# A change to a kernel

A Trainium2 kernel in raw Bass. Each change is traced through the code before it is run; then its result is given, and at the end why.

## The inputs

From the reference program:

~~~python
kernel_name = 'mk_xattn_ffn_d1_seqx_r4_3297f5'
~~~

The reference program's inputs, by name, type and shape:

~~~text
x: float32 [32, 256, 256]
ctx_1024: float32 [32, 77, 256]
L0_xattn_Wq: float32 [256, 256]
L0_xattn_bq: float32 [256]
L0_xattn_Wk: float32 [256, 256]
L0_xattn_bk: float32 [256]
L0_xattn_Wv: float32 [256, 256]
L0_xattn_bv: float32 [256]
L0_xattn_Wo: float32 [256, 256]
L0_xattn_bo: float32 [256]
L0_ffn_w1_w: float32 [1024, 256]
L0_ffn_w1_s: float32 [1024]
L0_ffn_w2_w: float32 [1024, 256]
L0_ffn_w2_s: float32 [1024]
L0_ffn_h1_w: float32 [1024, 1024]
L0_ffn_h1_s: float32 [1024]
L0_ffn_h2_w: float32 [1024, 1024]
L0_ffn_h2_s: float32 [1024]
L0_ffn_w3_w: float32 [256, 1024]
L0_ffn_w3_s: float32 [256]
~~~

## The kernel

This version passes the check below. Parts that the changes do not touch are left out, as marked.

~~~python
from contextlib import ExitStack
import concourse.bass as bass
from concourse import mybir
F32 = mybir.dt.float32
F32R = mybir.dt.float32r
I32 = mybir.dt.int32
ALU = mybir.AluOpType
ACT = mybir.ActivationFunctionType
AX_X = mybir.AxisListType.X
P = 128
B, TQ, TK, D = 32, 256, 77, 256
H = 8
HD = D // H
HID = 1024
TILE = 512
NB = TILE // TQ
NT = B // NB
NQ = TILE // P
KD = D // P
KH = HID // P
HG = H // 4
G2 = 2 * TK
def column_of(head):
    return 2 * (head % 4) + head // 4
SCALE = float(HD) ** -0.5
EPS = 1e-5
MASKED = -3.0e38
CHUNK = 2048
STAGES = 7
ORDER = [
    ("L1", 0), ("L1", 1), ("KV", 0), ("L1", 2), ("Q", 0), ("L1", 3), ("S", 0),
    ("L1", 4), ("MASK", 0), ("L1", 5), ("MAX", 0), ("S", 1), ("L1", 6), ("SUB", 0), ("L1", 7), ("L1E", 0),
# ... lines 33 to 39 left out
FFN = ("L1", "L1E", "L2", "L3", "L4")
NEXT = ("LN1S", "LN1A", "CTX")
def steps(ffn, att, nxt):
    return [(s, n) for s, n in ORDER if (ffn if s in FFN else nxt if s in NEXT else att)]
FIRST = [
    ("KV", 0), ("T1", 0), ("ROUND", 0), ("Q", 0), ("ROUND", 1), ("CHECK", 0), ("CHECK", 1), ("ROUND", 2),
    ("S", 0), ("MASK", 0), ("MAX", 0), ("S", 1), ("SUB", 0), ("EXP", 0), ("MASK", 1), ("MAX", 1), ("SOFT", 0),
    ("SUB", 1), ("ROUND", 3), ("EXP", 1), ("PT", 0), ("CHECK", 2), ("ROUND", 4), ("PT", 1), ("SOFT", 1),
    ("CHECK", 3), ("ROUND", 5), ("PV", 0), ("PT", 2), ("CHECK", 4), ("ROUND", 6), ("PT", 3), ("CHECK", 5), ("PV", 1),
    ("CHECK", 6), ("ROUND", 7), ("CHECK", 7), ("O", 0),
    ("ROUND", 8), ("CHECK", 8), ("ROUND", 9), ("CHECK", 9), ("ROUND", 10), ("CHECK", 10), ("COUNT", 0),
    ("LN2S", 0), ("LN2A", 0), ("LN1S", 0), ("T2", 0), ("LN1A", 0), ("CTX", 0),
]
def build_kernel(nc, x, x_t, ctx_t, w_att, vectors, w1, w2, h1, h2, w3, out):
    x_tiles = x.rearrange("(t p j) d -> t p j d", j=NQ, p=P)
    out_tiles = out.rearrange("(t p j) d -> t p j d", j=NQ, p=P)
    ctx_tiles = ctx_t.rearrange("t p k c -> t p (k c)")
    with ExitStack() as es:
        def sem(name):
            return es.enter_context(nc.semaphore(name))
        slab_bytes = 211936
        es.enter_context(nc.sbuf_tensor("slab", [P, slab_bytes // 4], F32))
        base = nc.sbuf_base - slab_bytes
        top = [base]
        def put(name, shape, dt=F32, at=None):
            n = 4
            for s in shape[1:]:
                n *= s
            if at is None:
                at = top[0]
                top[0] += (n + 31) // 32 * 32
                assert top[0] <= base + slab_bytes, (name, top[0] - base)
            return nc.alloc_sbuf_tensor_at(name, shape, dt, offset=at), at
        w1_sb, _ = put("w1_sb", [P, KD, HID], F32R)
        w2_sb, _ = put("w2_sb", [P, KD, HID], F32R)
        h1_sb, _ = put("h1_sb", [P, KH, HID], F32R)
        h2_sb, _ = put("h2_sb", [P, KH, HID], F32R)
        w3_sb, _ = put("w3_sb", [P, KH, D], F32R)
        a_hi, a_hi_at = put("a_hi", [P, KH, TILE], F32R)
        a_lo, a_lo_at = put("a_lo", [P, KH, TILE], F32R)
        b_hi, b_hi_at = put("b_hi", [P, KH, TILE], F32R)
        b_lo, b_lo_at = put("b_lo", [P, KH, TILE], F32R)
        a_f32, _ = put("a_f32", [P, KH, TILE], at=a_lo_at)
        b_f32, _ = put("b_f32", [P, KH, TILE], at=b_lo_at)
        ln1_rows, _ = put("ln1_rows", [P, 2, TILE], at=b_lo_at)
        q_t, _ = put("q_t", [P, HG, TILE], at=b_lo_at + 4096)
        ctx_sb, _ = put("ctx_sb", [P, KD, NB * TK], at=b_lo_at + 8192)
        stage = [put(f"stage{i}", [P, CHUNK], at=[a_hi_at, a_lo_at, b_hi_at][i // 2] + 8192 * (i % 2))[0]
                 for i in range(STAGES - 1)]
        ln2_hi, ln2_at = put("ln2_hi", [P, KD, TILE], F32R)
        ln2_lo, _ = put("ln2_lo", [P, KD, TILE], F32R)
        attn_t, _ = put("attn_t", [TK, H, TQ], at=ln2_at)
        w_att_sb, _ = put("w_att_sb", [P, 4, KD, D])
        wq_sb, wk_sb, wv_sb, wo_sb = (w_att_sb[:, i] for i in range(4))
        x_in, _ = put("x_in", [P, NQ, D])
        xln, _ = put("xln", [P, NQ, D])
        ln1_t, _ = put("ln1_t", [P, KD, TILE])
        x1_keep, keep_at = put("x1_keep", [P, NQ, D])
        out_sb, _ = put("out_sb", [P, NQ, D])
        stage.append(put("stage6", [P, CHUNK], at=keep_at)[0])
        k_t, _ = put("k_t", [P, HG, NB * TK])
        v_sb, _ = put("v_sb", [TK, NB, D])
        probs, probs_at = put("probs", [P, NQ, H * TK])
        heads_t, _ = put("heads_t", [P, KD, TILE], at=probs_at)
        x1, _ = put("x1", [P, NQ, D], at=probs_at + 2 * H * TK * 4)
        ring = [put(f"ring{i}", [P, P])[0] for i in range(2)]
        id32, _ = put("id32", [P, P])
        mask, _ = put("mask", [P, TK])
        n_small = 4 * KH + 2 * KD
        vec, _ = put("vec", [P, n_small + 3 * D])
        s1_sb, s2_sb, h1s_sb, h2s_sb = (vec[:, KH * i:KH * (i + 1)] for i in range(4))
        bq_sb, bk_sb = (vec[:, 4 * KH + KD * i:4 * KH + KD * (i + 1)] for i in range(2))
        bo_sb, bv_sb, s3_sb = (vec[:, n_small + D * i:n_small + D * (i + 1)] for i in range(3))
        mx, _ = put("mx", [P, NQ, H])
        total, _ = put("total", [P, NQ, H])
        rtotal, _ = put("rtotal", [P, NQ, H])
# ... lines 116 to 119 left out
        ln1_stat, _ = put("ln1_stat", [P, 2, NQ])
        spare, _ = put("spare", [P, 1])
        warm, _ = put("warm", [P, 1])
        eps, _ = put("eps", [P, NQ])
        minus_half, _ = put("minus_half", [P, NQ])
        inexact, _ = put("inexact", [P, 11])
        inexact_row, _ = put("inexact_row", [P, 1])
        ones, _ = put("ones", [P, 1])
        flag, _ = put("flag", [1, 1], I32)
        rows_dram = nc.dram_tensor("ln1_rows_dram", (2, TILE), F32, kind="Internal").ap()
        fb = es.enter_context(nc.psum_tensor("ffn_banks", [P, 4, 512], F32))
        ab = es.enter_context(nc.psum_tensor("att_banks", [P, 4, 512], F32))
        x_loaded, ctx_loaded, stored = sem("x_loaded"), sem("ctx_loaded"), sem("stored")
        att_w_loaded, vec_loaded = sem("att_w_loaded"), sem("vec_loaded")
        staged = [sem(f"staged{i}") for i in range(STAGES)]
        ring_loaded = [sem("ring_loaded0"), sem("ring_loaded1")]
        ring_used = sem("ring_used")
        const_set, id_ready = sem("const_set"), sem("id_ready")
        dve_consts = sem("dve_consts")
        rounded, checked, row_summed = sem("rounded"), sem("checked"), sem("row_summed")
        flag_summed, flag_ready = sem("flag_summed"), sem("flag_ready")
        ln_stats = [sem("ln1_stats"), sem("ln2_stats")]
        ln_mv = [sem("ln1_mv"), sem("ln2_mv")]
        ln_veps = [sem("ln1_veps"), sem("ln2_veps")]
        ln_rstd = [sem("ln1_rstd"), sem("ln2_rstd")]
        ln_ready = [sem("ln1_ready"), sem("ln2_ready")]
        xt_loaded, rows_written, rows_loaded = sem("xt_loaded"), sem("rows_written"), sem("rows_loaded")
# ... lines 147 to 152 left out
        pt_ready, pt_act_done, pt_dve_done = sem("pt_ready"), sem("pt_act_done"), sem("pt_dve_done")
        pv_ready, heads_done, o_ready = sem("pv_ready"), sem("heads_done"), sem("o_ready")
        x_biased, x1_done, x1_kept = sem("x_biased"), sem("x1_done"), sem("x1_kept")
        t2_ready, ln2hi_done, ln2t_done = sem("t2_ready"), sem("ln2hi_done"), sem("ln2t_done")
# ... lines 157 to 159 left out
        l3_ready, gelu3_done, h3_done = sem("l3_ready"), sem("gelu3_done"), sem("h3_done")
        l4_ready, out_scaled, out_ready = sem("l4_ready"), sem("out_scaled"), sem("out_ready")
        pieces = []
        for dram, kept, cols in ((w1, w1_sb, HID), (w2, w2_sb, HID), (h1, h1_sb, HID), (h2, h2_sb, HID), (w3, w3_sb, D)):
            k_piece = CHUNK // cols
            for k in range(0, dram.shape[1], k_piece):
                pieces.append((dram[:, k:k + k_piece].rearrange("p k n -> p (k n)"),
                               kept[:, k:k + k_piece].rearrange("p k n -> p (k n)")))
        NP = len(pieces)
        def general_chunks(step, n):
            if step == "L1":
                return [w[:, k, n * P:(n + 1) * P] for w in (w1, w2) for k in range(KD)]
            if step in ("L2", "L3"):
                w = h1 if step == "L2" else h2
                return [w[:, k, n * P:(n + 1) * P] for k in range(KH)]
            if step == "L4":
                return [w3[:, k, c * P:(c + 1) * P] for _ in range(2) for c in range(KD) for k in range(KH)]
            return []
        CHUNKS = sum(len(general_chunks(s, n)) for s, n in ORDER if s in FFN)
        chunk_base = {}
        at = 0
# ... lines 181 to 185 left out
        def whole_program(eng, one_pass):
            with eng.Fori(0, NT - 2) as f:
                one_pass(f, f + 1, True)
            one_pass(NT - 2, NT - 1, False)
            one_pass(NT - 1, None, False)
        @block.sync
        def _(sp):
            def load_x(t):
                src = x_tiles[t] if isinstance(t, int) else x_tiles[bass.ds(t, 1)].rearrange("a p j d -> (a p) j d")
                sp.dma_start(x_in[:], src).then_inc(x_loaded, 16)
            def load_xt(t):
                src = x_t[t] if isinstance(t, int) else x_t[bass.ds(t, 1)].rearrange("a p k q -> (a p) k q")
                sp.dma_start(ln1_t[:], src).then_inc(xt_loaded, 16)
            def write_rows(t):
                sp.wait_ge(ln_rstd[0], 2 * t + 2)
                sp.dma_start(rows_dram.rearrange("s (p j) -> p s j", p=P), ln1_stat[:]).then_inc(rows_written, 16)
            def load_rows(t):
                sp.wait_ge(rows_written, 16 * (t + 1))
                src = rows_dram.rearrange("s q -> (s q)").unsqueeze(0).broadcast_to([P, 2 * TILE])
                sp.dma_start(ln1_rows[:].rearrange("p s q -> p (s q)"), src).then_inc(rows_loaded, 16)
            def load_ctx(t):
                src = ctx_tiles[t] if isinstance(t, int) else ctx_tiles[bass.ds(t, 1)].rearrange("a p c -> (a p) c")
                sp.dma_start(ctx_sb[:].rearrange("p k c -> p (k c)"), src).then_inc(ctx_loaded, 16)
            def load_piece(c):
                if c >= STAGES:
                    sp.wait_ge(checked, c - STAGES + 1)
                sp.dma_start(stage[c % STAGES][:], pieces[c][0]).then_inc(staged[c % STAGES], 16)
            def one_pass(f, a, nxt, general):
                for step, n in steps(True, a is not None, nxt) if f is not None else FIRST:
                    if step in FFN and general:
                        for i, src in enumerate(general_chunks(step, n)):
                            c = chunk_base[step, n] + i
                            sp.wait_ge(ring_used, CHUNKS * f + c + 1)
                            sp.dma_start(ring[c % 2][:], src).then_inc(ring_loaded[c % 2], 16)
                    if step == "CHECK" and n + STAGES < NP:
                        load_piece(n + STAGES)
                    if step == "O" and nxt:
                        if f is None:
                            sp.wait_ge(v_ready, a + 1)
                        sp.wait_ge(x1_done, a + 1)
                        load_x(a + 1)
                        load_xt(a + 1)
                    if step == "LN1S" and nxt:
                        write_rows(a + 1)
                    if step == "CTX":
                        if f is None:
                            load_rows(a + 1)
                        else:
                            sp.wait_ge(l3_ready, KH * f + KH)
                            load_rows(a + 1)
                            load_ctx(a + 1)
                    if step == "O" and f is None:
                        load_ctx(a + 1)
                    if step == "L4" and n == 1:
                        sp.wait_ge(out_ready, 2 * f + 4)
                        dst = out_tiles[f] if isinstance(f, int) else out_tiles[bass.ds(f, 1)].rearrange("a p j d -> (a p) j d")
                        sp.dma_start(dst, out_sb[:]).then_inc(stored, 16)
            load_x(0)
            load_ctx(0)
            sp.dma_start(vec[:], vectors).then_inc(vec_loaded, 16)
            sp.dma_start(w_att_sb[:], w_att).then_inc(att_w_loaded, 16)
            for c in range(STAGES):
                load_piece(c)
            one_pass(None, 0, True, False)
            sp.wait_ge(flag_ready, 1)
            count = sp.value_load(flag[0:1, 0:1], min_val=0, max_val=1 << 23)
            with sp.If(count > 0):
                whole_program(sp, lambda f, a, nxt: one_pass(f, a, nxt, True))
            with sp.Else():
                whole_program(sp, lambda f, a, nxt: one_pass(f, a, nxt, False))
            sp.wait_ge(stored, 16 * (NT + 1))
        @block.tensor
        def _(pe):
            def product(psum, w_sb, rows, hi, lo, ready, base_n, w_is_moving=False):
                for k in range(rows):
                    if ready is not None:
                        pe.wait_ge(ready, base_n + k + 1)
                    for part, x_ap in enumerate((hi(k), lo(k))):
                        left, right = (x_ap, w_sb(k)) if w_is_moving else (w_sb(k), x_ap)
                        mm = nc.tensor.matmul(psum, left, right, start=(k == 0 and part == 0),
                                              stop=(k == rows - 1 and part == 1))
                return mm
            def product_general(psum, c, f, rows, hi, lo, ready, base_n, w_is_moving=False):
                for k in range(rows):
                    if ready is not None:
                        pe.wait_ge(ready, base_n + k + 1)
                    pe.wait_ge(ring_loaded[(c + k) % 2], (16 * (CHUNKS // 2)) * f + 16 * ((c + k) // 2 + 1))
                    for part, x_ap in enumerate((hi(k).bitcast(F32), lo(k).bitcast(F32))):
                        w_ap = ring[(c + k) % 2][:]
                        left, right = (x_ap, w_ap) if w_is_moving else (w_ap, x_ap)
                        mm = nc.tensor.matmul(psum, left, right, start=(k == 0 and part == 0),
                                              stop=(k == rows - 1 and part == 1))
                    mm.then_inc(ring_used, 1)
                return mm
            def signal(sem_, general):
                if general:
                    nc.tensor.drain().then_inc(sem_, 1)
            def transpose_ln2(a):
                pe.wait_ge(ln_ready[1], a + 1)
                for k in range(KD):
                    for j in range(NQ):
                        mm = nc.tensor.transpose(ab[:, k, j * P:(j + 1) * P], xln[:, j, k * P:(k + 1) * P], id32[:])
                mm.then_inc(t2_ready, 1)
            def one_pass(f, a, nxt, general):
                for step, n in steps(True, a is not None, nxt) if f is not None else FIRST:
                    c0 = chunk_base.get((step, n))
# ... lines 292 to 348 left out
                    if step == "KV":
                        pe.wait_ge(ctx_loaded, 16 * (a + 1))
                        for m in range(HG):
                            for k in range(KD):
                                mm = nc.tensor.matmul(ab[:, 2, m * NB * TK:(m + 1) * NB * TK], wk_sb[:, k, m * P:(m + 1) * P],
                                                      ctx_sb[:, k, :], start=(k == 0), stop=(k == KD - 1))
                        mm.then_inc(k_ready, 1)
                        for b in range(NB):
                            for k in range(KD):
                                mm = nc.tensor.matmul(ab[0:TK, 3, b * D:(b + 1) * D], ctx_sb[:, k, b * TK:(b + 1) * TK],
                                                      wv_sb[:, k, :], start=(k == 0), stop=(k == KD - 1))
                        mm.then_inc(v_ready, 1)
                    if step == "Q":
                        pe.wait_ge(ln1t_done, a + 1)
                        for m in range(HG):
                            for k in range(KD):
                                mm = nc.tensor.matmul(ab[:, m, :], wq_sb[:, k, m * P:(m + 1) * P], ln1_t[:, k, :],
                                                      start=(k == 0), stop=(k == KD - 1))
                        mm.then_inc(q_ready, 1)
                    if step == "S":
                        if n == 0:
# ... lines 370 to 395 left out
                    if step == "PV":
                        pe.wait_ge(pt_act_done, NQ * a + 2 * n + 2)
                        pe.wait_ge(pt_dve_done, NQ * a + 2 * n + 2)
                        bank = (2, 0)[n]
                        for g in range(HG):
                            for h in range(4):
                                mm = nc.tensor.matmul(ab[HD * h:HD * (h + 1), bank, g * TQ:(g + 1) * TQ],
                                                      v_sb[:, n, (4 * g + h) * HD:(4 * g + h + 1) * HD],
                                                      attn_t[:, 4 * g + h, :], start=True, stop=True)
                        mm.then_inc(pv_ready, 1)
                    if step == "O":
                        pe.wait_ge(heads_done, NB * a + NB)
                        for j in range(NQ):
                            for k in range(KD):
                                mm = nc.tensor.matmul(ab[:, 2 + j // 2, (j % 2) * D:(j % 2 + 1) * D],
                                                      heads_t[:, k, j * P:(j + 1) * P], wo_sb[:, k, :],
                                                      start=(k == 0), stop=(k == KD - 1))
                        mm.then_inc(o_ready, 1)
                    if step == "T2" and f is not None:
                        transpose_ln2(a)
            pe.wait_ge(id_ready, 1)
            pe.wait_ge(att_w_loaded, 16)
            one_pass(None, 0, True, False)
            pe.wait_ge(row_summed, 1)
            nc.tensor.matmul(fb[0:1, 0, 0:1], inexact_row[:], ones[:], start=True, stop=True).then_inc(flag_summed, 1)
            pe.wait_ge(flag_ready, 1)
            count = pe.value_load(flag[0:1, 0:1], min_val=0, max_val=1 << 23)
            with pe.If(count > 0):
                transpose_ln2(0)
                whole_program(pe, lambda f, a, nxt: one_pass(f, a, nxt, True))
            with pe.Else():
                transpose_ln2(0)
                whole_program(pe, lambda f, a, nxt: one_pass(f, a, nxt, False))
        @block.scalar
        def _(act):
            def one_pass(f, a, nxt):
                for step, n in steps(True, a is not None, nxt) if f is not None else FIRST:
                    if step == "ROUND":
                        act.wait_ge(staged[n % STAGES], 16 * (n // STAGES + 1))
                        nc.scalar.copy(pieces[n][1], stage[n % STAGES][:]).then_inc(rounded, 1)
                    if step == "L1":
                        act.wait_ge(gate_ready, KH * f + n + 1)
                        nc.scalar.activation(a_f32[:, n, :], fb[:, 2 * (n % 2), :], ACT.Silu,
                                             scale=s1_sb[:, n:n + 1]).then_inc(silu_done, 1)
                    if step == "L1" and n == 0:
                        act.wait_ge(x1_done, f + 1)
                        act.wait_ge(out_ready, 2 * f + 2)
                        nc.scalar.copy(x1_keep[:], x1[:]).then_inc(x1_kept, 1)
                    if (step == "L1" and n > 0) or step == "L1E":
                        m = n - 1 if step == "L1" else KH - 1
                        act.wait_ge(up_used, KH * f + m + 1)
                        nc.scalar.copy(a_hi[:, m, :], a_f32[:, m, :]).then_inc(h1_hi_done, 1)
                    if step in ("L2", "L3"):
                        f32, hi, scale, ready, done = ((b_f32, b_hi, h1s_sb, l2_ready, gelu2_done) if step == "L2"
# ... lines 450 to 468 left out
                    if step == "S":
# ... lines 470 to 472 left out
                        nc.scalar.copy(probs[:, 2 * n:2 * n + 2, :].rearrange("p j (h x) -> p j h x", h=4),
                                       ab[:, :, 0:2 * G2].rearrange("p h (j x) -> p j h x", j=2)).then_inc(s_copied, 1)
                    if step == "EXP":
                        act.wait_ge(shifted, NB * a + n + 1)
                        nc.scalar.activation(probs[:, 2 * n:2 * n + 2, :], probs[:, 2 * n:2 * n + 2, :],
                                             ACT.Exp, scale=SCALE).then_inc(exp_done, 1)
                    if step == "PT":
                        act.wait_ge(pt_ready, NQ * a + n + 1)
                        q0 = (n % 2) * P
                        pair = (2, 0, 0, 2)[n]
                        nc.scalar.copy(attn_t[:, 0:4, q0:q0 + P],
                                       ab[0:TK, pair, :].rearrange("p (h q) -> p h q", h=4)).then_inc(pt_act_done, 1)
                        if f is None:
                            nc.scalar.copy(attn_t[:, 4:8, q0:q0 + P],
                                           ab[0:TK, pair + 1, :].rearrange("p (h q) -> p h q", h=4)).then_inc(pt_dve_done, 1)
                    if step == "PV":
                        act.wait_ge(pv_ready, NB * a + n + 1)
                        nc.scalar.copy(heads_t[:].rearrange("p g (j b q) -> p b g j q", j=NQ, b=NB)[:, n],
                                       ab[:, (2, 0)[n], :].rearrange("p (g q j) -> p g j q", g=HG, j=NQ)).then_inc(heads_done, 1)
                    if step == "T2":
                        act.wait_ge(t2_ready, a + 1)
                        nc.scalar.copy(ln2_hi[:], ab[:, 0:2, :]).then_inc(ln2hi_done, 1)
            act.wait_ge(dve_consts, 1)
            nc.scalar.activation(warm[:], eps[:, 0:1], ACT.Exp)
            act.wait_ge(vec_loaded, 16)
            one_pass(None, 0, True)
            whole_program(act, one_pass)
        @block.vector
        def _(dve):
            def ln_stats_of(src, i, a):
                for j in range(NQ):
                    op = nc.vector.bn_stats(st[i][:, j, :], src[:, j, :])
                op.then_inc(ln_stats[i], 1)
                dve.wait_ge(ln_stats[i], a + 1)
                nc.vector.memset(spare[:], 0.0)
                for j in range(NQ):
                    op = nc.vector.bn_aggr(mv[i][:, j, :], st[i][:, j, :])
                op.then_inc(ln_mv[i], 1)
            def ln_apply(src, i, a):
                dve.wait_ge(ln_rstd[i], 2 if i == 0 else a + 1)
                scale = ln1_stat[:, 1, :] if i == 0 else rstd2
                for j in range(NQ):
                    op = nc.vector.tensor_scalar(xln[:, j, :], src[:, j, :], mv[i][:, j, 0:1], scale[:, j:j + 1],
                                                 ALU.subtract, ALU.mult)
                op.then_inc(ln_ready[i], 1)
            def ln1_apply_transposed(a):
                def row(i):
                    return ln1_rows[:, i:i + 1, :].broadcast_to([P, KD, TILE])
                dve.wait_ge(xt_loaded, 16 * (a + 1))
                dve.wait_ge(rows_loaded, 16 * (a + 1))
                nc.vector.tensor_tensor(ln1_t[:], ln1_t[:], row(0), ALU.subtract).then_inc(centered, 1)
                dve.wait_ge(centered, a)
                nc.vector.tensor_tensor(ln1_t[:], ln1_t[:], row(1), ALU.mult).then_inc(ln1t_done, 1)
            def heads_of(n):
                return probs[:, 2 * n:2 * n + 2, :].rearrange("p j (h c) -> p (j h) c", h=H)
            def per_head(t, n):
                return t[:, 2 * n:2 * n + 2, :].rearrange("p j h -> p (j h)")
            def over_keys(t, n):
                return per_head(t, n).unsqueeze(2).broadcast_to([P, 2 * H, TK])
            def one_pass(f, a, nxt):
                for step, n in steps(True, a is not None, nxt) if f is not None else FIRST:
                    if step == "COUNT":
                        dve.wait_ge(checked, NP)
                        nc.vector.tensor_reduce(inexact_row[:], inexact[:], AX_X, ALU.add).then_inc(row_summed, 1)
                        dve.wait_ge(flag_summed, 1)
                        nc.vector.tensor_copy(flag[:], fb[0:1, 0, 0:1]).then_inc(flag_ready, 1)
                    if step == "CHECK":
                        dve.wait_ge(rounded, n + 1)
                        nc.vector.scalar_tensor_tensor(out=stage[n % STAGES][:], in0=stage[n % STAGES][:], scalar=1.0,
                                                       in1=pieces[n][1].bitcast(F32), op0=ALU.mult, op1=ALU.not_equal,
                                                       accum_out=inexact[:, n:n + 1]).then_inc(checked, 1)
                    if step == "L1":
                        dve.wait_ge(up_ready, KH * f + n + 1)
                        dve.wait_ge(silu_done, KH * f + n + 1)
                        nc.vector.scalar_tensor_tensor(out=a_f32[:, n, :], in0=fb[:, 2 * (n % 2) + 1, :], scalar=s2_sb[:, n:n + 1],
                                                       in1=a_f32[:, n, :], op0=ALU.mult, op1=ALU.mult).then_inc(up_used, 1)
                    if (step == "L1" and n > 0) or step == "L1E":
                        m = n - 1 if step == "L1" else KH - 1
# ... lines 551 to 574 left out
                    if step == "MAX":
                        dve.wait_ge(masked, NB * a + n + 1)
                        nc.vector.tensor_reduce(per_head(mx, n), heads_of(n), AX_X, ALU.max).then_inc(max_done, 1)
                    if step == "SUB":
                        dve.wait_ge(max_done, NB * a + n + 1)
                        nc.vector.tensor_tensor(heads_of(n), heads_of(n), over_keys(mx, n), ALU.subtract).then_inc(shifted, 1)
                    if step == "SOFT":
                        dve.wait_ge(exp_done, NB * a + n + 1)
                        nc.vector.tensor_reduce(per_head(total, n), heads_of(n), AX_X, ALU.add).then_inc(sum_done, 1)
                        dve.wait_ge(sum_done, NB * a + n + 1)
                        nc.vector.reciprocal(per_head(rtotal, n), per_head(total, n)).then_inc(rsum_done, 1)
                        dve.wait_ge(rsum_done, NB * a + n + 1)
                        nc.vector.tensor_tensor(heads_of(n), heads_of(n), over_keys(rtotal, n), ALU.mult).then_inc(probs_ready, 1)
                    if step == "PT" and f is not None:
                        dve.wait_ge(pt_ready, NQ * a + n + 1)
                        q0 = (n % 2) * P
                        nc.vector.tensor_copy(attn_t[:, 4:8, q0:q0 + P],
                                              ab[0:TK, (2, 0, 0, 2)[n] + 1, :].rearrange("p (h q) -> p h q", h=4))\
                            .then_inc(pt_dve_done, 1)
                    if step == "O":
                        dve.wait_ge(o_ready, a + 1)
# ... lines 596 to 605 left out
                    if step == "T2":
                        dve.wait_ge(ln2hi_done, a + 1)
                        nc.vector.tensor_tensor(ln2_lo[:], ab[:, 0:2, :], ln2_hi[:].bitcast(F32), ALU.subtract).then_inc(ln2t_done, 1)
                    if step == "LN1S":
                        dve.wait_ge(x_loaded, 16 * (a + 2))
# ... lines 611 to 615 left out
            nc.vector.memset(minus_half[:], -0.5).then_inc(dve_consts, 1)
            nc.vector.memset(flag[:], 0).then_inc(ring_used, 2)
            nc.vector.memset(spare[:], 0.0).then_inc(xt_loaded, 16)
            nc.vector.memset(inexact[:], 0.0).then_inc(rows_loaded, 16)
            nc.vector.memset(inexact_row[:], 0.0).then_inc(stored, 16)
            dve.wait_ge(x_loaded, 16)
            ln_stats_of(x_in, 0, 0)
            ln_apply(x_in, 0, 0)
            dve.wait_ge(vec_loaded, 16)
            dve.wait_ge(out_ready, 2)
            one_pass(None, 0, True)
            whole_program(dve, one_pass)
        @block.gpsimd
        def _(pool):
            def rstd_of(i, a):
                pool.wait_ge(ln_mv[i], a + 1)
                nc.gpsimd.tensor_tensor(veps[i][:], mv[i][:, :, 1], eps[:], ALU.add).then_inc(ln_veps[i], 1)
                if i == 0:
                    nc.gpsimd.tensor_copy(ln1_stat[:, 0, :], mv[0][:, :, 0]).then_inc(ln_rstd[0], 1)
                pool.wait_ge(ln_veps[i], a + 1)
                nc.gpsimd.tensor_tensor(ln1_stat[:, 1, :] if i == 0 else rstd2, veps[i][:], minus_half[:], ALU.pow)\
                    .then_inc(ln_rstd[i], 1)
            def add_bias(a):
                if isinstance(a, int) and a == 0:
                    pool.wait_ge(ln_ready[0], 1)
                nc.gpsimd.tensor_tensor(x_in[:], x_in[:], bo_sb.unsqueeze(1).broadcast_to([P, NQ, D]), ALU.add)\
                    .then_inc(x_biased, 1)
            def one_pass(f, a, nxt):
                for step, n in steps(True, a is not None, nxt) if f is not None else FIRST:
                    if step == "LN2S":
                        rstd_of(1, a)
                    if step == "LN1S":
                        rstd_of(0, a + 1)
                        add_bias(a + 1)
                    if step == "L4":
                        half = slice(2 * n, 2 * n + 2)
                        pool.wait_ge(out_scaled, 2 * f + n + 3)
                        if n == 0:
                            pool.wait_ge(x1_kept, f + 1)
                        nc.gpsimd.tensor_tensor(out_sb[:, half, :], out_sb[:, half, :], x1_keep[:, half, :], ALU.add)\
                            .then_inc(out_ready, 1)
            nc.gpsimd.memset(id32[:], 0.0).then_inc(const_set, 1)
            nc.gpsimd.memset(mask[:], 0.0).then_inc(const_set, 1)
            pool.wait_ge(const_set, 2)
            nc.gpsimd.affine_select(out=id32[:], in_=id32[:], compare_op=ALU.not_equal, fill=1.0, base=0,
                                    pattern=[[-1, P]], channel_multiplier=1).then_inc(id_ready, 1)
            nc.gpsimd.affine_select(out=mask[:], in_=mask[:], compare_op=ALU.is_ge, fill=MASKED, base=0,
                                    pattern=[[-1, TK]], channel_multiplier=1).then_inc(out_ready, 2)
            pool.wait_ge(dve_consts, 1)
            rstd_of(0, 0)
            pool.wait_ge(vec_loaded, 16)
            add_bias(0)
            one_pass(None, 0, True)
            whole_program(pool, one_pass)
def kernel(**inputs):
# ... lines 671 to 674 left out
    def rows(name):
        w = np.asarray(inputs[name]).T
        return np.ascontiguousarray(w.reshape(-1, P, w.shape[1]).transpose(1, 0, 2))
    def per_feature(name):
        return np.asarray(inputs[name]).reshape(-1, P).T
    def over_rows(name):
        v = np.asarray(inputs[name])
        return np.broadcast_to(v, (P, v.shape[0]))
    ctx = np.asarray(inputs["ctx_1024"]).reshape(NT, NB * TK, KD, P)
    arrays = {
# ... lines 685 to 688 left out
        "vectors": np.ascontiguousarray(np.concatenate(
            [per_feature("L0_ffn_" + n) for n in ("w1_s", "w2_s", "h1_s", "h2_s")]
            + [per_feature("L0_xattn_" + n) for n in ("bq", "bk")]
            + [over_rows("L0_xattn_" + n) for n in ("bo", "bv")] + [over_rows("L0_ffn_w3_s")], axis=1)),
        "w1": rows("L0_ffn_w1_w"), "w2": rows("L0_ffn_w2_w"), "h1": rows("L0_ffn_h1_w"),
        "h2": rows("L0_ffn_h2_w"), "w3": rows("L0_ffn_w3_w"),
    }
    nc = bacc.Bacc("TRN2", target_bir_lowering=False, num_devices=1)
    dram = {f"in_{k}": v for k, v in arrays.items()}
    args = {k: nc.dram_tensor(f"in_{k}", v.shape, mb.dt.from_np(v.dtype), kind="ExternalInput").ap() for k, v in arrays.items()}
    out = nc.dram_tensor("out_0", (B * TQ, D), mb.dt.float32, kind="ExternalOutput").ap()
# ... lines 700 to 703 left out
~~~

## The check

Each version is built for the chip and then run in the instruction-level simulator with its race detector on. The run must end, and the outputs must be finite and agree with the reference within bounds. A version can fail by a data race, a semaphore race, a deadlock, NaN or inf, wrong values, a read of memory that it has not written, or a refusal by the build. The simulator fills memory that was never written with NaN and refuses most reads of bytes that still belong to an earlier tile.

## Change 1, to the kernel above

~~~diff
--- before.py
+++ after.py
@@ -26,7 +26,6 @@
 EPS = 1e-5
 MASKED = -3.0e38
 CHUNK = 2048
-STAGES = 7
 ORDER = [
     ("L1", 0), ("L1", 1), ("KV", 0), ("L1", 2), ("Q", 0), ("L1", 3), ("S", 0),
     ("L1", 4), ("MASK", 0), ("L1", 5), ("MAX", 0), ("S", 1), ("L1", 6), ("SUB", 0), ("L1", 7), ("L1E", 0),
@@ -42,13 +41,11 @@
 def steps(ffn, att, nxt):
     return [(s, n) for s, n in ORDER if (ffn if s in FFN else nxt if s in NEXT else att)]
 FIRST = [
-    ("KV", 0), ("T1", 0), ("ROUND", 0), ("Q", 0), ("ROUND", 1), ("CHECK", 0), ("CHECK", 1), ("ROUND", 2),
-    ("S", 0), ("MASK", 0), ("MAX", 0), ("S", 1), ("SUB", 0), ("EXP", 0), ("MASK", 1), ("MAX", 1), ("SOFT", 0),
-    ("SUB", 1), ("ROUND", 3), ("EXP", 1), ("PT", 0), ("CHECK", 2), ("ROUND", 4), ("PT", 1), ("SOFT", 1),
-    ("CHECK", 3), ("ROUND", 5), ("PV", 0), ("PT", 2), ("CHECK", 4), ("ROUND", 6), ("PT", 3), ("CHECK", 5), ("PV", 1),
-    ("CHECK", 6), ("ROUND", 7), ("CHECK", 7), ("O", 0),
-    ("ROUND", 8), ("CHECK", 8), ("ROUND", 9), ("CHECK", 9), ("ROUND", 10), ("CHECK", 10), ("COUNT", 0),
-    ("LN2S", 0), ("LN2A", 0), ("LN1S", 0), ("T2", 0), ("LN1A", 0), ("CTX", 0),
+    ("KV", 0), ("T1", 0), ("CHECK", 0), ("Q", 0), ("CHECK", 1), ("S", 0), ("MASK", 0), ("MAX", 0), ("S", 1), ("SUB", 0),
+    ("CHECK", 2), ("EXP", 0), ("MASK", 1), ("MAX", 1), ("SOFT", 0), ("SUB", 1), ("EXP", 1), ("CHECK", 3),
+    ("PT", 0), ("PT", 1), ("CHECK", 4), ("SOFT", 1), ("PV", 0), ("PT", 2), ("CHECK", 5), ("PT", 3), ("PV", 1),
+    ("CHECK", 6), ("CHECK", 7), ("O", 0), ("SPIN", 6), ("CHECK", 8), ("LN2S", 0), ("LN2A", 0), ("T2", 0), ("CHECK", 9),
+    ("CHECK", 10), ("LN1S", 0), ("COUNT", 0), ("LN1A", 0), ("CTX", 0),
 ]
 def build_kernel(nc, x, x_t, ctx_t, w_att, vectors, w1, w2, h1, h2, w3, out):
     x_tiles = x.rearrange("(t p j) d -> t p j d", j=NQ, p=P)
@@ -70,11 +67,16 @@
                 top[0] += (n + 31) // 32 * 32
                 assert top[0] <= base + slab_bytes, (name, top[0] - base)
             return nc.alloc_sbuf_tensor_at(name, shape, dt, offset=at), at
-        w1_sb, _ = put("w1_sb", [P, KD, HID], F32R)
-        w2_sb, _ = put("w2_sb", [P, KD, HID], F32R)
-        h1_sb, _ = put("h1_sb", [P, KH, HID], F32R)
-        h2_sb, _ = put("h2_sb", [P, KH, HID], F32R)
-        w3_sb, _ = put("w3_sb", [P, KH, D], F32R)
+        w1_sb, w1_at = put("w1_sb", [P, KD, HID], F32R)
+        w1_bits, _ = put("w1_bits", [P, KD, HID], at=w1_at)
+        w2_sb, w2_at = put("w2_sb", [P, KD, HID], F32R)
+        w2_bits, _ = put("w2_bits", [P, KD, HID], at=w2_at)
+        h1_sb, h1_at = put("h1_sb", [P, KH, HID], F32R)
+        h1_bits, _ = put("h1_bits", [P, KH, HID], at=h1_at)
+        h2_sb, h2_at = put("h2_sb", [P, KH, HID], F32R)
+        h2_bits, _ = put("h2_bits", [P, KH, HID], at=h2_at)
+        w3_sb, w3_at = put("w3_sb", [P, KH, D], F32R)
+        w3_bits, _ = put("w3_bits", [P, KH, D], at=w3_at)
         a_hi, a_hi_at = put("a_hi", [P, KH, TILE], F32R)
         a_lo, a_lo_at = put("a_lo", [P, KH, TILE], F32R)
         b_hi, b_hi_at = put("b_hi", [P, KH, TILE], F32R)
@@ -84,8 +86,7 @@
         ln1_rows, _ = put("ln1_rows", [P, 2, TILE], at=b_lo_at)
         q_t, _ = put("q_t", [P, HG, TILE], at=b_lo_at + 4096)
         ctx_sb, _ = put("ctx_sb", [P, KD, NB * TK], at=b_lo_at + 8192)
-        stage = [put(f"stage{i}", [P, CHUNK], at=[a_hi_at, a_lo_at, b_hi_at][i // 2] + 8192 * (i % 2))[0]
-                 for i in range(STAGES - 1)]
+        junk = [put(f"junk{i}", [P, CHUNK], at=[a_hi_at, a_lo_at, b_hi_at][i // 2] + 8192 * (i % 2))[0] for i in range(6)]
         ln2_hi, ln2_at = put("ln2_hi", [P, KD, TILE], F32R)
         ln2_lo, _ = put("ln2_lo", [P, KD, TILE], F32R)
         attn_t, _ = put("attn_t", [TK, H, TQ], at=ln2_at)
@@ -94,9 +95,8 @@
         x_in, _ = put("x_in", [P, NQ, D])
         xln, _ = put("xln", [P, NQ, D])
         ln1_t, _ = put("ln1_t", [P, KD, TILE])
-        x1_keep, keep_at = put("x1_keep", [P, NQ, D])
+        x1_keep, _ = put("x1_keep", [P, NQ, D])
         out_sb, _ = put("out_sb", [P, NQ, D])
-        stage.append(put("stage6", [P, CHUNK], at=keep_at)[0])
         k_t, _ = put("k_t", [P, HG, NB * TK])
         v_sb, _ = put("v_sb", [TK, NB, D])
         probs, probs_at = put("probs", [P, NQ, H * TK])
@@ -109,7 +109,7 @@
         vec, _ = put("vec", [P, n_small + 3 * D])
         s1_sb, s2_sb, h1s_sb, h2s_sb = (vec[:, KH * i:KH * (i + 1)] for i in range(4))
         bq_sb, bk_sb = (vec[:, 4 * KH + KD * i:4 * KH + KD * (i + 1)] for i in range(2))
-        bo_sb, bv_sb, s3_sb = (vec[:, n_small + D * i:n_small + D * (i + 1)] for i in range(3))
+        bv_sb, bo_sb, s3_sb = (vec[:, n_small + D * i:n_small + D * (i + 1)] for i in range(3))
         mx, _ = put("mx", [P, NQ, H])
         total, _ = put("total", [P, NQ, H])
         rtotal, _ = put("rtotal", [P, NQ, H])
@@ -123,6 +123,7 @@
         eps, _ = put("eps", [P, NQ])
         minus_half, _ = put("minus_half", [P, NQ])
         inexact, _ = put("inexact", [P, 11])
+        inexact_max, _ = put("inexact_max", [P, 1])
         inexact_row, _ = put("inexact_row", [P, 1])
         ones, _ = put("ones", [P, 1])
         flag, _ = put("flag", [1, 1], I32)
@@ -130,13 +131,15 @@
         fb = es.enter_context(nc.psum_tensor("ffn_banks", [P, 4, 512], F32))
         ab = es.enter_context(nc.psum_tensor("att_banks", [P, 4, 512], F32))
         x_loaded, ctx_loaded, stored = sem("x_loaded"), sem("ctx_loaded"), sem("stored")
-        att_w_loaded, vec_loaded = sem("att_w_loaded"), sem("vec_loaded")
-        staged = [sem(f"staged{i}") for i in range(STAGES)]
+        kv_w_loaded, q_w_loaded, o_w_loaded = sem("kv_w_loaded"), sem("q_w_loaded"), sem("o_w_loaded")
+        vec_loaded, rows_vec_loaded = sem("vec_loaded"), sem("rows_vec_loaded")
+        piece_loaded = [sem(f"piece_loaded{i}") for i in range(11)]
         ring_loaded = [sem("ring_loaded0"), sem("ring_loaded1")]
         ring_used = sem("ring_used")
         const_set, id_ready = sem("const_set"), sem("id_ready")
         dve_consts = sem("dve_consts")
-        rounded, checked, row_summed = sem("rounded"), sem("checked"), sem("row_summed")
+        act_checked, dve_checked, max_checked, row_summed = (sem("act_checked"), sem("dve_checked"), sem("max_checked"),
+                                                              sem("row_summed"))
         flag_summed, flag_ready = sem("flag_summed"), sem("flag_ready")
         ln_stats = [sem("ln1_stats"), sem("ln2_stats")]
         ln_mv = [sem("ln1_mv"), sem("ln2_mv")]
@@ -160,12 +163,14 @@
         l3_ready, gelu3_done, h3_done = sem("l3_ready"), sem("gelu3_done"), sem("h3_done")
         l4_ready, out_scaled, out_ready = sem("l4_ready"), sem("out_scaled"), sem("out_ready")
         pieces = []
-        for dram, kept, cols in ((w1, w1_sb, HID), (w2, w2_sb, HID), (h1, h1_sb, HID), (h2, h2_sb, HID), (w3, w3_sb, D)):
+        for dram, kept, cols in ((w1, w1_bits, HID), (w2, w2_bits, HID), (h1, h1_bits, HID), (h2, h2_bits, HID), (w3, w3_bits, D)):
             k_piece = CHUNK // cols
             for k in range(0, dram.shape[1], k_piece):
                 pieces.append((dram[:, k:k + k_piece].rearrange("p k n -> p (k n)"),
                                kept[:, k:k + k_piece].rearrange("p k n -> p (k n)")))
         NP = len(pieces)
+        def low_halves(n):
+            return pieces[n][1].bitcast(mybir.dt.uint16).rearrange("p (c two) -> p c two", two=2)[:, :, 0]
         def general_chunks(step, n):
             if step == "L1":
                 return [w[:, k, n * P:(n + 1) * P] for w in (w1, w2) for k in range(KD)]
@@ -207,9 +212,7 @@
                 src = ctx_tiles[t] if isinstance(t, int) else ctx_tiles[bass.ds(t, 1)].rearrange("a p c -> (a p) c")
                 sp.dma_start(ctx_sb[:].rearrange("p k c -> p (k c)"), src).then_inc(ctx_loaded, 16)
             def load_piece(c):
-                if c >= STAGES:
-                    sp.wait_ge(checked, c - STAGES + 1)
-                sp.dma_start(stage[c % STAGES][:], pieces[c][0]).then_inc(staged[c % STAGES], 16)
+                sp.dma_start(pieces[c][1], pieces[c][0]).then_inc(piece_loaded[c], 16)
             def one_pass(f, a, nxt, general):
                 for step, n in steps(True, a is not None, nxt) if f is not None else FIRST:
                     if step in FFN and general:
@@ -217,8 +220,6 @@
                             c = chunk_base[step, n] + i
                             sp.wait_ge(ring_used, CHUNKS * f + c + 1)
                             sp.dma_start(ring[c % 2][:], src).then_inc(ring_loaded[c % 2], 16)
-                    if step == "CHECK" and n + STAGES < NP:
-                        load_piece(n + STAGES)
                     if step == "O" and nxt:
                         if f is None:
                             sp.wait_ge(v_ready, a + 1)
@@ -242,9 +243,14 @@
                         sp.dma_start(dst, out_sb[:]).then_inc(stored, 16)
             load_x(0)
             load_ctx(0)
-            sp.dma_start(vec[:], vectors).then_inc(vec_loaded, 16)
-            sp.dma_start(w_att_sb[:], w_att).then_inc(att_w_loaded, 16)
-            for c in range(STAGES):
+            sp.dma_start(w_att_sb[:, 1:3], w_att[:, 1:3]).then_inc(kv_w_loaded, 16)
+            sp.dma_start(vec[:, 0:n_small + D], vectors[:, 0:n_small + D]).then_inc(vec_loaded, 16)
+            sp.dma_start(w_att_sb[:, 0], w_att[:, 0]).then_inc(q_w_loaded, 16)
+            load_piece(0)
+            load_piece(1)
+            sp.dma_start(vec[:, n_small + D:], vectors[:, n_small + D:]).then_inc(rows_vec_loaded, 16)
+            sp.dma_start(w_att_sb[:, 3], w_att[:, 3]).then_inc(o_w_loaded, 16)
+            for c in range(2, NP):
                 load_piece(c)
             one_pass(None, 0, True, False)
             sp.wait_ge(flag_ready, 1)
@@ -280,12 +286,9 @@
             def signal(sem_, general):
                 if general:
                     nc.tensor.drain().then_inc(sem_, 1)
-            def transpose_ln2(a):
-                pe.wait_ge(ln_ready[1], a + 1)
-                for k in range(KD):
-                    for j in range(NQ):
-                        mm = nc.tensor.transpose(ab[:, k, j * P:(j + 1) * P], xln[:, j, k * P:(k + 1) * P], id32[:])
-                mm.then_inc(t2_ready, 1)
+            def spin(count):
+                for _ in range(count):
+                    nc.tensor.matmul(fb[:, 3, 0:P], id32[:], id32[:], start=True, stop=True)
             def one_pass(f, a, nxt, general):
                 for step, n in steps(True, a is not None, nxt) if f is not None else FIRST:
                     c0 = chunk_base.get((step, n))
@@ -360,6 +363,8 @@
                         mm.then_inc(v_ready, 1)
                     if step == "Q":
                         pe.wait_ge(ln1t_done, a + 1)
+                        if f is None:
+                            pe.wait_ge(q_w_loaded, 16)
                         for m in range(HG):
                             for k in range(KD):
                                 mm = nc.tensor.matmul(ab[:, m, :], wq_sb[:, k, m * P:(m + 1) * P], ln1_t[:, k, :],
@@ -405,34 +410,42 @@
                         mm.then_inc(pv_ready, 1)
                     if step == "O":
                         pe.wait_ge(heads_done, NB * a + NB)
+                        if f is None:
+                            pe.wait_ge(o_w_loaded, 16)
                         for j in range(NQ):
                             for k in range(KD):
                                 mm = nc.tensor.matmul(ab[:, 2 + j // 2, (j % 2) * D:(j % 2 + 1) * D],
                                                       heads_t[:, k, j * P:(j + 1) * P], wo_sb[:, k, :],
                                                       start=(k == 0), stop=(k == KD - 1))
                         mm.then_inc(o_ready, 1)
-                    if step == "T2" and f is not None:
-                        transpose_ln2(a)
+                    if step == "T2":
+                        pe.wait_ge(ln_ready[1], a + 1)
+                        for k in range(KD):
+                            for j in range(NQ):
+                                mm = nc.tensor.transpose(ab[:, k, j * P:(j + 1) * P], xln[:, j, k * P:(k + 1) * P], id32[:])
+                        mm.then_inc(t2_ready, 1)
+                    if step == "SPIN":
+                        spin(n)
             pe.wait_ge(id_ready, 1)
-            pe.wait_ge(att_w_loaded, 16)
+            spin(12)
+            pe.wait_ge(kv_w_loaded, 16)
             one_pass(None, 0, True, False)
             pe.wait_ge(row_summed, 1)
             nc.tensor.matmul(fb[0:1, 0, 0:1], inexact_row[:], ones[:], start=True, stop=True).then_inc(flag_summed, 1)
             pe.wait_ge(flag_ready, 1)
             count = pe.value_load(flag[0:1, 0:1], min_val=0, max_val=1 << 23)
             with pe.If(count > 0):
-                transpose_ln2(0)
                 whole_program(pe, lambda f, a, nxt: one_pass(f, a, nxt, True))
             with pe.Else():
-                transpose_ln2(0)
                 whole_program(pe, lambda f, a, nxt: one_pass(f, a, nxt, False))
         @block.scalar
         def _(act):
             def one_pass(f, a, nxt):
                 for step, n in steps(True, a is not None, nxt) if f is not None else FIRST:
-                    if step == "ROUND":
-                        act.wait_ge(staged[n % STAGES], 16 * (n // STAGES + 1))
-                        nc.scalar.copy(pieces[n][1], stage[n % STAGES][:]).then_inc(rounded, 1)
+                    if step == "CHECK" and n % 2 == 0:
+                        act.wait_ge(piece_loaded[n], 16)
+                        nc.scalar.activation(junk[n // 2][:], low_halves(n), ACT.Copy, accum_out=inexact[:, n:n + 1])\
+                            .then_inc(act_checked, 1)
                     if step == "L1":
                         act.wait_ge(gate_ready, KH * f + n + 1)
                         nc.scalar.activation(a_f32[:, n, :], fb[:, 2 * (n % 2), :], ACT.Silu,
@@ -532,15 +545,17 @@
             def one_pass(f, a, nxt):
                 for step, n in steps(True, a is not None, nxt) if f is not None else FIRST:
                     if step == "COUNT":
-                        dve.wait_ge(checked, NP)
-                        nc.vector.tensor_reduce(inexact_row[:], inexact[:], AX_X, ALU.add).then_inc(row_summed, 1)
+                        dve.wait_ge(dve_checked, NP // 2)
+                        dve.wait_ge(act_checked, NP - NP // 2)
+                        nc.vector.tensor_reduce(inexact_max[:], inexact[:], AX_X, ALU.max).then_inc(max_checked, 1)
+                        dve.wait_ge(max_checked, 1)
+                        nc.vector.tensor_scalar(inexact_row[:], inexact_max[:], 0.0, 1.0, ALU.not_equal, ALU.mult)\
+                            .then_inc(row_summed, 1)
                         dve.wait_ge(flag_summed, 1)
                         nc.vector.tensor_copy(flag[:], fb[0:1, 0, 0:1]).then_inc(flag_ready, 1)
-                    if step == "CHECK":
-                        dve.wait_ge(rounded, n + 1)
-                        nc.vector.scalar_tensor_tensor(out=stage[n % STAGES][:], in0=stage[n % STAGES][:], scalar=1.0,
-                                                       in1=pieces[n][1].bitcast(F32), op0=ALU.mult, op1=ALU.not_equal,
-                                                       accum_out=inexact[:, n:n + 1]).then_inc(checked, 1)
+                    if step == "CHECK" and n % 2 == 1:
+                        dve.wait_ge(piece_loaded[n], 16)
+                        nc.vector.tensor_reduce(inexact[:, n:n + 1], low_halves(n), AX_X, ALU.max).then_inc(dve_checked, 1)
                     if step == "L1":
                         dve.wait_ge(up_ready, KH * f + n + 1)
                         dve.wait_ge(silu_done, KH * f + n + 1)
@@ -616,12 +631,13 @@
             nc.vector.memset(minus_half[:], -0.5).then_inc(dve_consts, 1)
             nc.vector.memset(flag[:], 0).then_inc(ring_used, 2)
             nc.vector.memset(spare[:], 0.0).then_inc(xt_loaded, 16)
-            nc.vector.memset(inexact[:], 0.0).then_inc(rows_loaded, 16)
+            nc.vector.memset(inexact_max[:], 0.0).then_inc(rows_loaded, 16)
             nc.vector.memset(inexact_row[:], 0.0).then_inc(stored, 16)
             dve.wait_ge(x_loaded, 16)
             ln_stats_of(x_in, 0, 0)
             ln_apply(x_in, 0, 0)
             dve.wait_ge(vec_loaded, 16)
+            dve.wait_ge(rows_vec_loaded, 16)
             dve.wait_ge(out_ready, 2)
             one_pass(None, 0, True)
             whole_program(dve, one_pass)
@@ -663,7 +679,7 @@
                                     pattern=[[-1, TK]], channel_multiplier=1).then_inc(out_ready, 2)
             pool.wait_ge(dve_consts, 1)
             rstd_of(0, 0)
-            pool.wait_ge(vec_loaded, 16)
+            pool.wait_ge(rows_vec_loaded, 16)
             add_bias(0)
             one_pass(None, 0, True)
             whole_program(pool, one_pass)
@@ -689,7 +705,7 @@
         "vectors": np.ascontiguousarray(np.concatenate(
             [per_feature("L0_ffn_" + n) for n in ("w1_s", "w2_s", "h1_s", "h2_s")]
             + [per_feature("L0_xattn_" + n) for n in ("bq", "bk")]
-            + [over_rows("L0_xattn_" + n) for n in ("bo", "bv")] + [over_rows("L0_ffn_w3_s")], axis=1)),
+            + [over_rows("L0_xattn_" + n) for n in ("bv", "bo")] + [over_rows("L0_ffn_w3_s")], axis=1)),
         "w1": rows("L0_ffn_w1_w"), "w2": rows("L0_ffn_w2_w"), "h1": rows("L0_ffn_h1_w"),
         "h2": rows("L0_ffn_h2_w"), "w3": rows("L0_ffn_w3_w"),
     }
~~~

### Trace

1. Hunks in order.
- `STAGES` is removed. `FIRST` loses `ROUND`, gains `("SPIN", 6)`, and moves `T2` and `LN1S` ahead of `COUNT`.
- F32 views `w1_bits`..`w3_bits` are placed at the weights' addresses.
- `stage` becomes `junk[0..5]`; `stage6` over `x1_keep`/`out_sb` goes away.
- `vec` order becomes bv, bo, s3, with the host array to match; `inexact_max` is added.
- Semaphores: `kv_w_loaded`, `q_w_loaded`, `o_w_loaded`, `rows_vec_loaded`, eleven `piece_loaded`, `act_checked`, `dve_checked`, `max_checked`.
- Pieces are DMAed straight into the weights; `load_piece` loses its wait.
- PE: `spin` on `fb[:, 3, 0:P]`, waits split, `T2` run inside `FIRST`.
- ACT/DVE: `CHECK` is split by parity over `low_halves(n)`; `COUNT` is rewritten; the memset of `inexact` becomes one of `inexact_max`.
- Pool: waits `rows_vec_loaded`.

2. Space. Weights 90112, a/b 65536, ln2 8192, `w_att_sb` 8192, five 4096-byte tiles 20480: 192512. `k_t` 1248, `v_sb` 2048, `probs` 9856, ring 1024, `id32` 512, mask 320, `vec` 3232, three statistics tiles 384: 211136. The printed small tiles from `ln1_stat` to `flag`, old ones, come to 320. Slab is 211936, so 480 remain for four unprinted lines, which fitted before. Growth is 32 bytes, since each `put(..., at=w1_at)` adds none. If those lines hold two `st` (96 each), two `mv`, two `veps` and `rstd2` (32 each), they take 352, leaving 128, then 96 after the change. The unprinted lines keep this from being exact, but no overflow appears.

3. Piece counts. `k_piece` is 2 for HID columns: w1 1, w2 1, h1 4, h2 4; for w3 it is 8, giving 1. NP = 11. ACT takes n = 0,2,..,10: six increments; DVE takes 1,3,..,9: five. `dve_checked, NP // 2` waits 5 and `act_checked, NP - NP // 2` waits 6. `junk[n // 2]` runs 0..5. All eleven CHECKs are in `FIRST`. Counts match.

4. Are the weights written before PE reads them, under another name? `sp.dma_start(pieces[c][1], pieces[c][0])` writes `w1_bits`, the same bytes as `w1_sb`. Piece 0: DMA increments `piece_loaded[0]` by 16; ACT waits 16, reads, increments `act_checked`; DVE waits 6 in `COUNT`, then raises `row_summed`; PE waits `row_summed`. Piece 5 goes by `dve_checked`, piece 10 by `act_checked` again. Each semaphore serves one DMA and is waited at the full 16, as the Trainium skill requires for landed data. PE's FFN matmuls follow `flag_ready`. Ordered.

5. Is a DMA of F32 into the F32R weights a cast? The Trainium skill, in "DMA: Bandwidth & Descriptors", says a float32r destination always casts and casting is SWDGE only. The destination here is `w1_bits`, F32, so this is a plain SP copy. The raw words then reach float32r matmuls unrounded on the fast path. That path runs only if every low 16-bit half is zero, so each word carries at most bf16's bits, which is a stricter test than the former rounded-equals-original one. Otherwise `count > 0` selects the general path, reading `w1`..`w3` from DRAM with F32 operands. Values hold either way, provided the detector is right.

6. Detector. `pieces[n][1].bitcast(mybir.dt.uint16)` is [P, 4096]; the rearrange and `[:, :, 0]` give [P, 2048], step 2, starting on the word: the low half in little-endian. `junk` is [P, 2048] F32, equal count. ACT sums at most 2048*65535, about 1.3e8, finite, non-negative, and nonzero if any half is nonzero. DVE takes a max along the free axis. Both read SBUF at 2-byte alignment.

7. Does dropping the memset of `inexact` leave a column unwritten? Column n even comes from `accum_out=inexact[:, n:n + 1]`, column n odd from `tensor_reduce`; all eleven are written before `COUNT` reads. Would `accum_out` add to old bytes in SBUF? The skill describes the accumulator as adding results along the free dim in the engine's accumulator, with an output. It does not spell out the reset per instruction. This remains the one residual doubt; the operand is named an output and nothing printed makes it an input.

8. `COUNT`: `inexact_max` by reduce, `max_checked` waited at 1, then `tensor_scalar` not_equal 0 times 1 gives 0 or 1; PE sums 128 rows to at most 128. The read-after-write has its semaphore. `inexact_max`'s memset keeps the `rows_loaded` 16 credit, so `rows_loaded` thresholds stand.

9. `junk` memory. Slots cover a_hi, a_lo and b_hi, not b_lo, where `ln1_rows`, `q_t` and `ctx_sb` live. Later writers of a_*/b_hi come after `gate_ready`, i.e. after PE passed `flag_ready`, itself after `act_checked` 6. The DVE checks write no junk. No overlap in time. `x1_keep` and `out_sb` lose an alias, which only loosens.

10. Split loads. `wk_sb`, `wv_sb` are `w_att_sb` 1 and 2: `kv_w_loaded` before `FIRST`. `wq_sb` 0: `q_w_loaded` in Q. `wo_sb` 3: `o_w_loaded` in O. `vec`: n_small = 36, first DMA covers columns 0..291, so scales, bq, bk and bv; second covers 292..803, bo and s3. ACT waits the first; Pool reads `bo_sb` after `rows_vec_loaded`; DVE waits both. The host concatenation has bv, bo, s3. Parts of ACT's pass are unprinted; a use of s3 there would come in L4, after the flag chain that follows DVE's waits.

11. Spins. `spin(12)` follows `id_ready`, reads `id32`, writes fb bank 3, quadrants 0..3, with `start=True`. Who else touches fb before L1? `COUNT` reads bank 0. The next writer of bank 3 is PE itself, in program order, and matmuls complete in order by "TensorE: Matmul & The Clock Gate". No collision, and the later L1 group resets bits.

12. `T2` moved. PE waits `ln_ready[1]` 1, transposes `xln` into ab banks 0 and 1. Last readers there are ACT in PT and PV 1; PE already waited `heads_done` in O. ACT copies to `ln2_hi`, DVE waits `ln2hi_done`, writes `ln2_lo`. `attn_t` beneath is last read by PV, before `pv_ready`, `heads_done`. The removed `transpose_ln2(0)` calls are replaced once, so `t2_ready` is still 1 for a = 0.

13. Could the new order deadlock? DVE: LN2A, T2 (needs PE and ACT T2, whose queues have no flag wait), CHECK 9, LN1S (x load issued by SP at O after `v_ready`, `x1_done`), COUNT, LN1A. ACT: CHECK 8, T2, CHECK 10. Pool: LN2S, LN1S. SP: `write_rows` waits `ln_rstd[0]` 4, from Pool's LN1S; then `load_rows`. PE reaches `row_summed` after T2. Attention steps keep the order S0, MASK0, MAX0, S1, SUB0, EXP0, .., PT0, PT1, PV0, PT2, PT3, PV1, with SOFT1 before PT2. Every wait has an earlier producer. SP's removed wait on `checked` guarded only the staging reuse that is gone.

14. Weighing. The riskiest new access is the DMA directly into the weights, closed by `dve.wait_ge(act_checked, NP - NP // 2)` and `dve.wait_ge(dve_checked, NP // 2)` before `row_summed`. The residual doubts are the strided uint16 operand with `accum_out` on ACT and unseen lines. The forecast is a pass.

Verdict before the run: it passes the check (chance of passing: 86 in 100).

### Result

The version read memory that it had not written, or went out of bounds.

~~~text
RuntimeError: Attempt to read data for sbuf tensor w1_sb_49 (id: 7) accessed memory that's potentially conflicting with
  - w1_bits_50 (line 69, 
~~~

## Why change 1 failed

Another version passed the same check. Against the failing version (the hunks that bear on the fault; 4 others are left out):

~~~diff
--- before.py
+++ after.py
@@ -41,11 +41,12 @@
 def steps(ffn, att, nxt):
     return [(s, n) for s, n in ORDER if (ffn if s in FFN else nxt if s in NEXT else att)]
 FIRST = [
-    ("KV", 0), ("T1", 0), ("CHECK", 0), ("Q", 0), ("CHECK", 1), ("S", 0), ("MASK", 0), ("MAX", 0), ("S", 1), ("SUB", 0),
-    ("CHECK", 2), ("EXP", 0), ("MASK", 1), ("MAX", 1), ("SOFT", 0), ("SUB", 1), ("EXP", 1), ("CHECK", 3),
-    ("PT", 0), ("PT", 1), ("CHECK", 4), ("SOFT", 1), ("PV", 0), ("PT", 2), ("CHECK", 5), ("PT", 3), ("PV", 1),
-    ("CHECK", 6), ("CHECK", 7), ("O", 0), ("SPIN", 6), ("CHECK", 8), ("LN2S", 0), ("LN2A", 0), ("T2", 0), ("CHECK", 9),
-    ("CHECK", 10), ("LN1S", 0), ("COUNT", 0), ("LN1A", 0), ("CTX", 0),
+    ("KV", 0), ("T1", 0), ("CHECK", 0), ("Q", 0), ("ROUND", 0), ("S", 0), ("MASK", 0), ("MAX", 0), ("S", 1), ("SUB", 0),
+    ("CHECK", 1), ("EXP", 0), ("MASK", 1), ("MAX", 1), ("SOFT", 0), ("CHECK", 2), ("SUB", 1), ("EXP", 1),
+    ("PT", 0), ("PT", 1), ("CHECK", 3), ("SOFT", 1), ("ROUND", 1), ("PV", 0), ("PT", 2), ("PT", 3), ("CHECK", 4),
+    ("ROUND", 2), ("PV", 1), ("ROUND", 3), ("CHECK", 5), ("ROUND", 4), ("O", 0), ("SPIN", 6), ("CHECK", 6), ("ROUND", 5),
+    ("CHECK", 7), ("LN2S", 0), ("ROUND", 6), ("ROUND", 7), ("LN2A", 0), ("CHECK", 8), ("T2", 0), ("ROUND", 8),
+    ("CHECK", 9), ("ROUND", 9), ("CHECK", 10), ("COUNT", 0), ("ROUND", 10), ("LN1S", 0), ("LN1A", 0), ("CTX", 0),
 ]
 def build_kernel(nc, x, x_t, ctx_t, w_att, vectors, w1, w2, h1, h2, w3, out):
     x_tiles = x.rearrange("(t p j) d -> t p j d", j=NQ, p=P)
@@ -138,8 +139,7 @@
         ring_used = sem("ring_used")
         const_set, id_ready = sem("const_set"), sem("id_ready")
         dve_consts = sem("dve_consts")
-        act_checked, dve_checked, max_checked, row_summed = (sem("act_checked"), sem("dve_checked"), sem("max_checked"),
-                                                              sem("row_summed"))
+        checked, rounded, max_checked, row_summed = sem("checked"), sem("rounded"), sem("max_checked"), sem("row_summed")
         flag_summed, flag_ready = sem("flag_summed"), sem("flag_ready")
         ln_stats = [sem("ln1_stats"), sem("ln2_stats")]
         ln_mv = [sem("ln1_mv"), sem("ln2_mv")]
@@ -163,10 +163,12 @@
         l3_ready, gelu3_done, h3_done = sem("l3_ready"), sem("gelu3_done"), sem("h3_done")
         l4_ready, out_scaled, out_ready = sem("l4_ready"), sem("out_scaled"), sem("out_ready")
         pieces = []
-        for dram, kept, cols in ((w1, w1_bits, HID), (w2, w2_bits, HID), (h1, h1_bits, HID), (h2, h2_bits, HID), (w3, w3_bits, D)):
+        for dram, bits, kept, cols in ((w1, w1_bits, w1_sb, HID), (w2, w2_bits, w2_sb, HID), (h1, h1_bits, h1_sb, HID),
+                                       (h2, h2_bits, h2_sb, HID), (w3, w3_bits, w3_sb, D)):
             k_piece = CHUNK // cols
             for k in range(0, dram.shape[1], k_piece):
                 pieces.append((dram[:, k:k + k_piece].rearrange("p k n -> p (k n)"),
+                               bits[:, k:k + k_piece].rearrange("p k n -> p (k n)"),
                                kept[:, k:k + k_piece].rearrange("p k n -> p (k n)")))
         NP = len(pieces)
         def low_halves(n):
@@ -433,6 +435,7 @@
             pe.wait_ge(row_summed, 1)
             nc.tensor.matmul(fb[0:1, 0, 0:1], inexact_row[:], ones[:], start=True, stop=True).then_inc(flag_summed, 1)
             pe.wait_ge(flag_ready, 1)
+            pe.wait_ge(rounded, NP)
             count = pe.value_load(flag[0:1, 0:1], min_val=0, max_val=1 << 23)
             with pe.If(count > 0):
                 whole_program(pe, lambda f, a, nxt: one_pass(f, a, nxt, True))
@@ -442,10 +445,10 @@
         def _(act):
             def one_pass(f, a, nxt):
                 for step, n in steps(True, a is not None, nxt) if f is not None else FIRST:
-                    if step == "CHECK" and n % 2 == 0:
+                    if step == "CHECK":
                         act.wait_ge(piece_loaded[n], 16)
-                        nc.scalar.activation(junk[n // 2][:], low_halves(n), ACT.Copy, accum_out=inexact[:, n:n + 1])\
-                            .then_inc(act_checked, 1)
+                        nc.scalar.activation(junk[n][:].bitcast(mybir.dt.bfloat16), low_halves(n), ACT.Copy,
+                                             accum_out=inexact[:, n:n + 1]).then_inc(checked, 1)
                     if step == "L1":
                         act.wait_ge(gate_ready, KH * f + n + 1)
                         nc.scalar.activation(a_f32[:, n, :], fb[:, 2 * (n % 2), :], ACT.Silu,
@@ -545,17 +545,16 @@
             def one_pass(f, a, nxt):
                 for step, n in steps(True, a is not None, nxt) if f is not None else FIRST:
                     if step == "COUNT":
-                        dve.wait_ge(dve_checked, NP // 2)
-                        dve.wait_ge(act_checked, NP - NP // 2)
+                        dve.wait_ge(checked, NP)
                         nc.vector.tensor_reduce(inexact_max[:], inexact[:], AX_X, ALU.max).then_inc(max_checked, 1)
                         dve.wait_ge(max_checked, 1)
                         nc.vector.tensor_scalar(inexact_row[:], inexact_max[:], 0.0, 1.0, ALU.not_equal, ALU.mult)\
                             .then_inc(row_summed, 1)
                         dve.wait_ge(flag_summed, 1)
                         nc.vector.tensor_copy(flag[:], fb[0:1, 0, 0:1]).then_inc(flag_ready, 1)
-                    if step == "CHECK" and n % 2 == 1:
-                        dve.wait_ge(piece_loaded[n], 16)
-                        nc.vector.tensor_reduce(inexact[:, n:n + 1], low_halves(n), AX_X, ALU.max).then_inc(dve_checked, 1)
+                    if step == "ROUND":
+                        dve.wait_ge(checked, n + 1)
+                        nc.vector.tensor_copy(pieces[n][2], pieces[n][1]).then_inc(rounded, 1)
                     if step == "L1":
                         dve.wait_ge(up_ready, KH * f + n + 1)
                         dve.wait_ge(silu_done, KH * f + n + 1)
~~~

The rule follows from the message and the stated check: the simulator refuses most reads made through one tensor's name of bytes that another overlapping tensor wrote last. The change adds `w1_bits, _ = put("w1_bits", [P, KD, HID], at=w1_at)`. It also fills the weights only by `sp.dma_start(pieces[c][1], pieces[c][0])`, where `pieces` now holds slices of `w1_bits` and of the four other `_bits` tensors. No printed line writes `w1_sb` any more; the old `nc.scalar.copy(pieces[n][1], stage[n % STAGES][:])` is gone. A read of `w1_sb` then finds its bytes in the hands of `w1_bits`. The reader is likely the fast-path FFN matmul, since both kinds of check read the `_bits` tensors; the message names no instruction and the L1 lines are left out.

The repair keeps both slices in each `pieces` entry, adds `nc.vector.tensor_copy(pieces[n][2], pieces[n][1]).then_inc(rounded, 1)` after the check of each piece, and holds PE at `pe.wait_ge(rounded, NP)`. The weights are thus written in place under the name that PE reads, which cures the ownership fault.

On a chip the bytes were already right: they landed before `row_summed`, and the fast path runs only when every low half is zero. The general path reads `ring`. Only the checker objects by the printed code; a chip was not run.

The trace in hindsight. Step 4 went wrong. It asked whether the weights are written "under another name", then answered "writes `w1_bits`, the same bytes as `w1_sb`" and checked only semaphores. It assumed that equal addresses make one tensor for the simulator. The stated check refuses a read of bytes that still belong to an earlier tile.

The passing kernel showed the difference. There `pieces[n][1]` was a slice of a weight tensor itself, `w1_sb` for piece 0, written by ACT under that name, and the F32 reading used `pieces[n][1].bitcast(F32)`, a view of the same tensor. The diff removes that write and allocates five second tensors instead. A search for a printed writer of `w1_sb` finds none.

Step 14 picked the right access as the riskiest but closed it with `act_checked` and `dve_checked`, which give order and not ownership. Step 5's argument about values holds, yet does not touch this fault. The byte sums in step 2 and the counts in step 3 recount correctly.

To carry over. When a change lays a second tensor over an existing one and moves the writes to the new name, look for a write under the old name before each read of it; shared addresses and correct semaphores do not satisfy this simulator.
